# Half-group loads, adds and stores for the last groups of the combine tail, and a lighter GpSimd scatter loop

A Trainium2 kernel in raw Bass, reviewed for correctness before it was run.

## The reference

~~~python
import numpy as np
import jax
import jax.numpy as jnp
def _softmax(x, axis=-1):
    return jax.nn.softmax(x, axis=axis)
def _gelu(x):
    return jax.nn.gelu(x, approximate=True)
def _silu(x):
    return jax.nn.silu(x)
def _sigmoid(x):
    return jax.nn.sigmoid(x)
def _layernorm(x, axis=-1, eps=1e-05):
    m = jnp.mean(x, axis=axis, keepdims=True)
    v = jnp.var(x, axis=axis, keepdims=True)
    return (x - m) / jnp.sqrt(v + eps)
def _scatter_add(tgt, idx, src, axis=0):
    return tgt.at[idx].add(src)
def _segment_sum(src, seg, n):
    return jax.ops.segment_sum(src, seg, n)
kernel_name = 'mk_flamingo_gated_d1_seqx_r8_c4bdaf'
def setup_inputs(seed: int=0):
    np.random.seed(seed)
    _w = jnp.asarray
    def _rec_inputs():
        import jax
        import jax.numpy as jnp
        _rk = jax.random.key(seed)
        x = -0.0003929 + 0.9999 * jax.random.normal(jax.random.fold_in(_rk, 1), (64, 64, 128), jnp.float32)
        _lenS = 64 - jax.random.randint(jax.random.fold_in(_rk, 7), (64,), 0, max(1, 64 // 4) + 1, jnp.int32)
        _lenS2 = 64 - jax.random.randint(jax.random.fold_in(_rk, 8), (64,), 0, max(1, 64 // 4) + 1, jnp.int32)
        _ctx_1024P = jax.random.normal(jax.random.fold_in(_rk, 11), (64, 16, 128), jnp.float32)
        _ctx_1024c = jax.random.dirichlet(jax.random.fold_in(_rk, 511), 0.3 * jnp.ones((16,), jnp.float32), (64, 64))
        _ctx_1024t = jnp.einsum('bsk,bkd->bsd', _ctx_1024c, _ctx_1024P)
        _ctx_1024t = _ctx_1024t * jax.lax.rsqrt(jnp.mean(jnp.square(_ctx_1024t)) + 1e-12) * 0.953939
        ctx_1024 = 2.81802e-05 + 1.00001 * (_ctx_1024t + 0.3 * jax.random.normal(jax.random.fold_in(_rk, 611), (64, 64, 128), jnp.float32))
        _g = jax.random.normal(jax.random.fold_in(_rk, 9001), (2, 1), jnp.float32)
        _g = jnp.sign(_g) * jnp.maximum(jnp.abs(_g), 1.0) + (_g == 0) * 1.0
        g_xattn = _g[0]
        g_ffn = _g[1]
        return (x, ctx_1024, g_xattn, g_ffn)
    x, ctx_1024, g_xattn, g_ffn = _rec_inputs()
    def _L0_xattn_setup():
        import jax, jax.numpy as jnp
        import numpy as np
        B, L, D = (4, 512, 128)
        key = jax.random.key(seed)
        k1, k2 = jax.random.split(key)
        Q = jax.random.normal(k1, (B, L, D), dtype=jnp.float32)
        K = jax.random.normal(k2, (B, L, D), dtype=jnp.float32)
        return {'Q': Q, 'K': K}
    _L0_xattn_all = _L0_xattn_setup()
    _L0_xattn_in = {k: v for k, v in _L0_xattn_all.items() if k in ()}
    del _L0_xattn_all
    def _L0_ffn_setup():
        import jax, jax.numpy as jnp
        import numpy as np
        D_MODEL = 128
        N_EXPERTS = 8
        TOP_K = 2
        HIDDEN = 4 * D_MODEL
        key = jax.random.key(seed)
        ks = jax.random.split(key, 6)
        B, S = (2, 256)
        x = jax.random.normal(ks[0], (B, S, D_MODEL), dtype=jnp.float32)
        shared_w1 = jax.random.normal(ks[1], (HIDDEN, D_MODEL), dtype=jnp.float32) * 0.02
        shared_w2 = jax.random.normal(ks[2], (D_MODEL, HIDDEN), dtype=jnp.float32) * 0.02
        experts_w1 = jax.random.normal(ks[3], (N_EXPERTS, HIDDEN, D_MODEL), dtype=jnp.float32) * 0.02
        experts_w2 = jax.random.normal(ks[4], (N_EXPERTS, D_MODEL, HIDDEN), dtype=jnp.float32) * 0.02
        gate_w = jax.random.normal(ks[5], (N_EXPERTS, D_MODEL), dtype=jnp.float32) * 0.02
        return {'x': x, 'shared_w1': shared_w1, 'shared_w2': shared_w2, 'experts_w1': experts_w1, 'experts_w2': experts_w2, 'gate_w': gate_w}
    _L0_ffn_all = _L0_ffn_setup()
    _L0_ffn_in = {k: v for k, v in _L0_ffn_all.items() if k in ('shared_w1', 'shared_w2', 'experts_w1', 'experts_w2', 'gate_w')}
    del _L0_ffn_all
    return {'x': x, 'ctx_1024': ctx_1024, 'g_xattn': g_xattn, 'g_ffn': g_ffn, 'L0_ffn_shared_w1': _L0_ffn_in['shared_w1'], 'L0_ffn_shared_w2': _L0_ffn_in['shared_w2'], 'L0_ffn_experts_w1': _L0_ffn_in['experts_w1'], 'L0_ffn_experts_w2': _L0_ffn_in['experts_w2'], 'L0_ffn_gate_w': _L0_ffn_in['gate_w']}
def reference(x, ctx_1024, g_xattn, g_ffn, L0_ffn_shared_w1, L0_ffn_shared_w2, L0_ffn_experts_w1, L0_ffn_experts_w2, L0_ffn_gate_w):
    import jax
    import jax.numpy as jnp
    def _L0_xattn_ref(Q, K):
        import jax, jax.numpy as jnp
        import numpy as np
        B, L, D = (4, 512, 128)
        scores = jnp.einsum('btd,bsd->bts', K, K)
        Lq = Q.shape[1]
        mask = jnp.tril(jnp.ones((Lq, Lq), dtype=scores.dtype))
        scores = scores * mask[None, :, :]
        Q_proj = jnp.einsum('bts,bsd->btd', scores, Q)
        return Q + Q_proj
    def _L0_ffn_ref(x, shared_w1, shared_w2, experts_w1, experts_w2, gate_w):
        import jax, jax.numpy as jnp
        import numpy as np
        D_MODEL = 128
        N_EXPERTS = 8
        TOP_K = 2
        HIDDEN = 4 * D_MODEL
        B, S, D = x.shape
        T = B * S
        x_flat = x.reshape(T, D)
        shared = jnp.einsum('td,dh->th', x_flat, shared_w1.T)
        shared = jnp.einsum('th,hd->td', jax.nn.silu(shared), shared_w2.T)
        gate_logits = x_flat @ gate_w.T
        top_k_gates, top_k_idx = jax.lax.top_k(gate_logits, TOP_K)
        top_k_gates = jax.nn.softmax(top_k_gates, axis=1)
        gates = jnp.zeros((T, N_EXPERTS), dtype=x.dtype)
        gates = gates.at[jnp.arange(T)[:, None], top_k_idx].set(top_k_gates)
        h = jnp.einsum('td,ehd->teh', x_flat, experts_w1)
        expert_out = jnp.einsum('teh,edh->ted', jax.nn.silu(h), experts_w2)
        selected = jnp.einsum('ted,te->td', expert_out, gates)
        return (shared + selected).reshape(B, S, D)
    x = x + jnp.tanh(g_xattn[0]) * _L0_xattn_ref(_layernorm(x, axis=-1), ctx_1024)
    x = x + jnp.tanh(g_ffn[0]) * _L0_ffn_ref(_layernorm(x, axis=-1), L0_ffn_shared_w1, L0_ffn_shared_w2, L0_ffn_experts_w1, L0_ffn_experts_w2, L0_ffn_gate_w)
    return x
_drawn_inputs = setup_inputs
def setup_inputs(seed=0):
    import zlib
    import numpy as np
    out = dict(_drawn_inputs(seed))
    spreads = {}
    factors = {'L0_ffn_shared_w1': 24.876,
     'L0_ffn_shared_w2': 21.879,
     'L0_ffn_experts_w1': 32.011,
     'L0_ffn_experts_w2': 28.559,
     'L0_ffn_gate_w': 32.069}
    for name, (base, spread) in spreads.items():
        noise = np.random.default_rng([zlib.crc32(name.encode()), seed]).standard_normal(out[name].shape)
        drawn = base * np.exp(spread * noise) if base else spread * noise
        out[name] = jnp.asarray(drawn.astype(out[name].dtype))
    for name, factor in factors.items():
        out[name] = (out[name] * factor).astype(out[name].dtype)
    return out
~~~

## The kernel before

This version passed the check below.

Parts that the change does not touch are left out, as marked.

~~~python
import concourse.bass as bass
from concourse import mybir
from contextlib import ExitStack
def flamingo_gated_moe(nc, xP, ctxT, g_both, sw1T, sw2T, w1T, w2T, gateT, outP):
    f32 = mybir.dt.float32
    bf16 = mybir.dt.bfloat16
    i32 = mybir.dt.int32
    u32 = mybir.dt.uint32
    ALU = mybir.AluOpType
    ACT = mybir.ActivationFunctionType
    AX = mybir.AxisListType.X
    ds = bass.ds
    P = 128
    S = 64
    D = 128
    T = xP.shape[1]
    H = sw1T.shape[1]
    E = gateT.shape[1]
    K = 2
    TILES = T // P
    HC = H // P
    G = 4
    GROUPS = TILES // G
    GW = G * D
    EPS = 1e-5
    PARTS = 2
    GB = 4
    GC = 6
    PART_TILES = (TILES + GB * G, (GROUPS - GB) * G)
    KINDS = 4
    SEGMENTS = KINDS * E
    USED = (K * T + E * (P - 1)) // P
    PAIRS = -(-(PART_TILES[0] * P - E * (2 * P - 1)) // (2 * P))
    FULL = 2 * PAIRS
    FIRST_DONE = PART_TILES[0] + E - 1
    GC_DONE = FIRST_DONE + (GC - GB) * G
    SPARE = USED - K * TILES
    P_SHIFT = P.bit_length() - 1
    PADS = E + SPARE
    REGION = T + P
    ROW = D + 4
    ID, SECOND, GAP = D, D + 1, D + 2
    X_RING = 12
    W_RING = 8
    Y_RING = 8
    UP_SLOTS = 4
    H_SLOTS = 6
    UP_AHEAD = 3
    Y_SLOTS = 3
    SET = 4
    X_SETS = 3
    T_AHEAD = 6
    HELD = 12
    COMBINE_AT = FIRST_DONE + 3
    UNITS = 2 * HC
    UNTIL = (7, 15, 22, 29, 36, 43, 49, 55)
    sets = [range(max(0, a), min(USED, a + SET)) for a in range(FULL % SET - SET, USED, SET)]
    SETS = len(sets)
    set_of = {b: s for s, blocks in enumerate(sets) for b in blocks}
    set_from = {blocks[0]: s for s, blocks in enumerate(sets)}
    WEIGHTS = PAIRS + USED - FULL
# ... lines 62 to 67 left out
    LOADS = ((0, 1), (1, 2), (2, 4), (4, 6), (6, 8))
    load_of = [next(i for i, (a, b) in enumerate(LOADS) if a <= g < b) for g in range(GROUPS)]
    stack = ExitStack()
    with stack:
        def sb(name, shape, dt=f32):
            return stack.enter_context(nc.sbuf_tensor(name, shape, dt))
        def sem(name):
            return stack.enter_context(nc.semaphore(name))
        x_dram = nc.dram_tensor("expert_rows", ((E + 1) * REGION, ROW), f32, kind="Internal").ap()
        y_dram = nc.dram_tensor("y_rows", (K * T + PADS * P, D), f32, kind="Internal").ap()
# ... lines 78 to 110 left out
        unused = sb("unused", [P, 2])
        q = sb("q", [P, 2, GW])
        scores = sb("scores", [P, 2, GW])
        sT = sb("sT", [P, 2, HC, GW])
        top = sb("top", [P, TILES, 8])
        top_at = sb("top_at", [P, 2, G, 8], u32)
# ... lines 117 to 123 left out
        slot = sb("slot", [P, TILES, K], i32)
        second_at = sb("second_at", [P, (GROUPS - GB) * G])
        offset_at = sb("offset_at", [P, (GROUPS - GB) * G, E])
        offset = sb("offset", [P, (GROUPS - GB) * G])
        count = sb("count", [P, PARTS * E])
        count_gc = sb("count_gc", [P, E])
# ... lines 130 to 136 left out
        end_row = sb("end_row", [1, E], i32)
        passed = sb("passed", [P, (USED - FULL) * SEGMENTS])
        steps = sb("steps", [P, (USED - FULL) * SEGMENTS])
        gained = sb("gained", [1, (USED - FULL) * SEGMENTS])
        expert_of = sb("expert_of", [P, USED])
        row_f = sb("row_f", [1, USED])
# ... lines 143 to 155 left out
        bank = [stack.enter_context(nc.psum_tensor(f"bank{i}", [P, 512], f32)) for i in range(8)]
# ... lines 157 to 204 left out
        sup_psum = sem("sup_psum")
        sT_done = sem("sT_done")
        sdown_done = sem("sdown_done")
        shared_out = sem("shared_out")
        shared_done = sem("shared_done")
        x_loaded = [sem(f"x_loaded{j}") for j in range(X_RING)]
        scattered = [sem(f"scattered{j}") for j in range(Y_RING)]
        w1_in = [sem(f"w1_in{j}") for j in range(W_RING)]
        xT_psum = sem("xT_psum")
        xT_done = sem("xT_done")
        up_psum = sem("up_psum")
        hT_done = sem("hT_done")
        y_psum = sem("y_psum")
        y_done = sem("y_done")
        y_loaded = [[sem(f"y_loaded{k}_{g}") for g in range(GROUPS)] for k in range(K)]
        half_done = sem("half_done")
        out_done = sem("out_done")
        stored = sem("stored")
        def at_least(eng, semaphore, value):
            if value > 0:
                eng.wait_ge(semaphore, value)
        def last_of(s):
            return sets[s][-1] + 1
        def part_of(g, k):
            return 0 if k == 0 or g < GB else 1
        def group(g):
            return slice(g * GW, (g + 1) * GW)
        def tile(g, t):
            return slice(g * GW + t * D, g * GW + (t + 1) * D)
        def in_range(g):
            return 0 <= g < GROUPS
        def first(g):
            return g, 1
        def second(g):
            return g + 2, 0
        def units_of(step):
            return range(UNTIL[step - 1] if step else 0, UNTIL[step])
        block = stack.enter_context(nc.Block())
        @block.sync
        def _(sp):
            for i, (a, b) in enumerate(LOADS):
                if i == 2:
                    sp.wait_ge(x_in[1], 16)
                sp.dma_start(xres[:, a * GW:b * GW], xP[:, a * GW:b * GW]).then_inc(x_in[i], 16)
                if i >= 2:
                    sp.dma_start(kT[:, a * GW:b * GW], ctxT[:, a * GW:b * GW]).then_inc(ctx_in[i], 16)
                if i == 2:
                    sp.dma_start(sw1[:, :], sw1T).then_inc(sw_in, 16)
                    sp.dma_start(sw2[:, :], sw2T).then_inc(sw_in, 16)
            for half in range(2):
                cols = slice(half * E * H // 2, (half + 1) * E * H // 2)
                sp.dma_start(w2[:, cols], w2T[:, cols]).then_inc(w2_in, 16)
            sp.wait_ge(consts_ready, 3)
            sp.dma_start(x_dram[E * REGION:E * REGION + SPARE * P, :].rearrange("(i p) d -> p i d", p=P), pad[:, E:, :]).then_inc(padded_out, 16)
            end_reg = [sp.alloc_register(f"sp_end{i}") for i in range(2)]
            weight_reg = [sp.alloc_register(f"sp_weight{i}") for i in range(2)]
            row_reg = [sp.alloc_register(f"sp_row{i}") for i in range(2)]
            def fill_end(e):
                sp.reg_load(end_reg[e % 2], end_row[0:1, e:e + 1])
                at = sp.snap(end_reg[e % 2], min_val=e * REGION, max_val=e * REGION + T)
                sp.dma_start(x_dram[ds(at, P), :], pad[:, e, :]).then_inc(padded_out, 16)
            def load_w1(i):
                slot_w = i % W_RING
                b = first_of(i)
                sp.reg_load(weight_reg[i % 2], weight_at[0:1, b:b + 1])
                at = sp.snap(weight_reg[i % 2], min_val=0, max_val=(E - 1) * H)
                at_least(sp, up_psum, last_with(first_of(i - W_RING)) + 1 if i >= W_RING else 0)
                sp.dma_start(w1_ring[:, slot_w], w1T[:, ds(at, H)]).then_inc(w1_in[slot_w], 16)
            def load_x(s):
                at_least(sp, xT_psum, s - X_SETS + 1)
                at_least(sp, gap_done, s - X_SETS + 1)
                for i, b in enumerate(sets[s]):
                    j = s % X_SETS * SET + i
                    sp.reg_load(row_reg[i % 2], row_at[0:1, b:b + 1])
                    at = sp.snap(row_reg[i % 2], min_val=0, max_val=E * REGION + (SPARE - 1) * P)
                    sp.dma_start(x_ring[:, j], x_dram[ds(at, P), :]).then_inc(x_loaded[j], 16)
            def y_complete(until):
                for j in range(Y_RING):
                    sp.wait_ge(scattered[j], 16 * len(range(j, until, Y_RING)))
            def load_y(k, g):
                sp.dma_start((kT, nT)[k][:, group(g)], y_by_token[k][:, group(g)]).then_inc(y_loaded[k][g], 16)
            def store(g):
                sp.wait_ge(out_done, g + 1)
                sp.dma_start(outP[:, group(g)], xres[:, group(g)]).then_inc(stored, 16)
            sp.wait_ge(tables_done, 1)
            load_w1(0)
            load_w1(1)
            sp.wait_ge(x_scattered[0], 16 * PART_TILES[0])
            load_x(0)
            load_x(1)
            load_w1(2)
            load_w1(3)
            load_x(2)
            for i in range(4, W_RING):
                load_w1(i)
            sp.wait_ge(end_row_done, 1)
            early_y = [(k, g) for g in range(GB) for k in range(K)] + [(0, g) for g in range(GB, GROUPS)]
            for b in range(USED):
                if weights_of(b) + W_RING == PAIRS:
                    sp.wait_ge(tables_done, PARTS)
                if b == first_of(weights_of(b)) and weights_of(b) + W_RING < WEIGHTS:
                    load_w1(weights_of(b) + W_RING)
                if b < E:
                    fill_end(b)
                if b in set_from and set_from[b] + X_SETS < SETS:
                    if sets[set_from[b] + X_SETS][0] == FULL:
                        sp.wait_ge(padded_out, 16 * (E + 1))
                        sp.wait_ge(x_scattered[1], 16 * PART_TILES[1])
                    load_x(set_from[b] + X_SETS)
                if b == COMBINE_AT:
                    sp.wait_ge(shared_done, GROUPS)
                    y_complete(FIRST_DONE)
                if b >= COMBINE_AT:
                    for k, g in early_y[2 * (b - COMBINE_AT):2 * (b - COMBINE_AT + 1)]:
                        load_y(k, g)
                if 0 <= b - COMBINE_AT - 6 < GB:
                    store(b - COMBINE_AT - 6)
                if b == GC_DONE + 3:
                    y_complete(GC_DONE)
                    for g in range(GB, GC):
                        load_y(1, g)
            for g in range(GB, GC):
                store(g)
            y_complete(USED)
            for g in range(GC, GROUPS):
                load_y(1, g)
            for g in range(GC, GROUPS):
                store(g)
            sp.wait_ge(stored, 16 * GROUPS)
        @block.gpsimd
        def _(pool):
            step = [0]
            def chained(instruction):
                step[0] += 1
                instruction.then_inc(pool_steps, 1)
                pool.wait_ge(pool_steps, step[0])
            chained(pool.memset(minus_half[:, :], -0.5))
            chained(pool.memset(ident[:, :], 0.0))
            chained(pool.affine_select(out=ident[:, :], in_=ident[:, :], compare_op=ALU.not_equal, fill=1.0,
                                       base=0, pattern=[[-1, P]], channel_multiplier=1))
            chained(pool.memset(ident4[:, :, :], 0.0))
            chained(pool.affine_select(out=ident4[:, :, :], in_=ident4[:, :, :], compare_op=ALU.not_equal, fill=1.0,
                                       base=0, pattern=[[0, G], [-1, P]], channel_multiplier=1))
            chained(pool.memset(mask[:, :], 1.0))
            chained(pool.affine_select(out=mask[:, :], in_=mask[:, :], compare_op=ALU.is_ge, fill=0.0,
                                       base=0, pattern=[[1, P]], channel_multiplier=-1))
            chained(pool.affine_select(out=mask[:, S:P], in_=mask[:, S:P], compare_op=ALU.is_ge, fill=0.0,
                                       base=-S, pattern=[[0, P - S]], channel_multiplier=1))
            pool.memset(unused[:, 0:1], 0.0).then_inc(consts_ready, 1)
            def norm(slot_kind, done):
                slot, kind = slot_kind
                chained(pool.tensor_tensor(rstd[:, slot, kind], var_eps[:, slot, kind], minus_half[:, :], ALU.pow))
                pool.tensor_tensor(shift[:, slot, kind], neg_mean[:, slot, kind], rstd[:, slot, kind], ALU.mult).then_inc(done, 1)
            def norm1(g):
                pool.wait_ge(stats1_done, g + 1)
                norm(first(g), shift1_done)
# ... lines 361 to 390 left out
            def scatter_x(g, t, k):
                i = g * G + t
                pool.indirect_dma_start(out=x_dram[:, :],
                                        out_offset=bass.IndirectOffsetOnAxis(ap=slot[:, i, k:k + 1], axis=0),
                                        in_=n[:, i, :], in_offset=None).then_inc(x_scattered[part_of(g, k)], 16)
            def pause():
                chained(pool.memset(spacer[:, :], 0.0))
            norm1(0)
# ... lines 399 to 401 left out
            norm1(2)
            norm2(1)
            norm1(3)
            block_constants()
            for g in range(GROUPS):
                pool.wait_ge(slots_done, g + 1)
                for i, (t, k) in enumerate([(t, k) for t in range(G) for k in range(K) if part_of(g, k) == 0]):
                    scatter_x(g, t, k)
                    if i % 2 == 1 and g < GB:
                        pause()
            later = [(g, t) for g in range(GB, GROUPS) for t in range(G)]
            pool.wait_ge(slots_done, GROUPS + 1)
            for i, (g, t) in enumerate(later[:HELD]):
                scatter_x(g, t, 1)
                if i % 2 == 1:
                    pause()
            def scatter_y(b):
                j = b % Y_RING
                pool.wait_ge(y_done, b + 1)
                pool.indirect_dma_start(out=y_dram[:, :],
                                        out_offset=bass.IndirectOffsetOnAxis(ap=dest[:, b:b + 1], axis=0),
                                        in_=y[:, j], in_offset=None).then_inc(scattered[j], 16)
            for b in range(USED):
                scatter_y(b)
                if b % 4 == 3 and HELD + b // 4 < len(later):
                    g, t = later[HELD + b // 4]
                    scatter_x(g, t, 1)
                if b < FULL and b % 2 == 1:
                    pause()
        @block.scalar
        def _(act):
            act.dma_start(kT[:, 0:GW], ctxT[:, 0:GW]).then_inc(ctx_in[0], 16)
            act.dma_start(kT[:, GW:2 * GW], ctxT[:, GW:2 * GW]).then_inc(ctx_in[1], 16)
            act.dma_start(tanh_g[:, :], g_both).then_inc(g_in, 16)
            act.dma_start(gT[:, :], gateT).then_inc(gT_in, 16)
            act.preload_act_table(ACT.Silu)
            def centre_and_scale(g):
                slot, kind = first(g)
                if g < GROUPS // 2:
                    act.wait_ge(shift1_done, g + 1)
                else:
                    act.wait_ge(pairs_done, g // 2 - 1)
                at_least(act, attn_psum, g - 1)
                for t in range(G):
                    act.activation(q[:, g % 2, t * D:(t + 1) * D], xres[:, tile(g, t)], ACT.Identity,
                                   bias=shift[:, slot, kind, t:t + 1], scale=rstd[:, slot, kind, t:t + 1]).then_inc(q_done, 1)
            def normalise(g):
                slot, kind = second(g)
                if g < 2:
                    act.wait_ge(shift2_done, g + 1)
                else:
                    act.wait_ge(pairs_done, g // 2)
                for t in range(G):
                    act.activation(n[:, g * G + t, 0:D], xres[:, tile(g, t)], ACT.Identity,
                                   bias=shift[:, slot, kind, t:t + 1], scale=rstd[:, slot, kind, t:t + 1]).then_inc(n_done, 1)
            def evacuate_nT(g):
                act.wait_ge(nT_psum, g + 1)
                act.activation(nT[:, group(g)], ps_n[:, :], ACT.Copy).then_inc(nT_done, 1)
            def after_units(some):
                for u in some:
                    g, j = divmod(u, UNITS)
                    if j % 2 == 0 and in_range(g):
                        i = HC * g + j // 2
                        act.wait_ge(sup_psum, i + 1)
                        at_least(act, sdown_done, g - 1)
                        act.activation(sT[:, g % 2, j // 2], ps_sup[i % 2][:, :], ACT.Silu).then_inc(sT_done, 1)
                    if j == UNITS - 1 and in_range(g - 1):
                        act.wait_ge(sdown_done, g)
                        act.activation(shared[:, group(g - 1)], ps_so[(g - 1) % 2][:, :], ACT.Copy, scale=tanh_g[:, 1:2])\
# ... lines 471 to 480 left out
            for s in range(GROUPS):
                evacuate_nT(s)
                some = units_of(s)
                if s % 2 == 0:
# ... lines 485 to 488 left out
                    after_units(some[:4])
                    if s > 0 and in_range(s + 1):
                        normalise(s + 1)
                else:
# ... lines 493 to 499 left out
            def set_gates(s):
                act.wait_ge(gap_done, s + 1)
                cols = slice(sets[s][0], last_of(s))
                act.activation(tanh_gap[:, cols], gap[:, cols], ACT.Tanh, scale=0.5).then_inc(gate_done, 1)
                act.wait_ge(gate_done, 2 * s + 1)
                act.activation(gate[:, cols], tanh_gap[:, cols], ACT.Identity, bias=half_g[:, :], scale=half_g[:, :])\
                    .then_inc(gate_done, 1)
            def silu(b):
# ... lines 508 to 526 left out
        def _(dve):
# ... lines 528 to 532 left out
            def mean_variance(g, slot_kind, which, part_done):
                slot, kind = slot_kind
                for t in range(G):
                    dve.bn_stats(stats[:, which, g % 2, t, :], xres[:, tile(g, t)]).then_inc(part_done, 1)
                dve.wait_ge(part_done, G * (2 * g + 1))
                for t in range(G):
                    dve.bn_aggr(mv[:, slot, kind, t, :], stats[:, which, g % 2, t, :]).then_inc(part_done, 1)
                dve.wait_ge(part_done, G * (2 * g + 2))
            def for_power(slot_kind):
                slot, kind = slot_kind
                dve.tensor_scalar(neg_mean[:, slot, kind], mv[:, slot, kind, :, 0], -1.0, None, ALU.mult)
                return dve.tensor_scalar(var_eps[:, slot, kind], mv[:, slot, kind, :, 1], EPS, None, ALU.add)
            def statistics1(g):
                dve.wait_ge(x_in[load_of[g]], 16)
                mean_variance(g, first(g), 0, stats1_part)
            def norms(slots, kinds):
                out, var = rstd[:, slots, kinds], var_eps[:, slots, kinds]
                bits, sq = half_bits[:, :, kinds], square[:, :, kinds]
                chained(dve.tensor_scalar(var, mv[:, slots, kinds, :, 1], EPS, None, ALU.add))
                chained(dve.tensor_scalar(bits, var.bitcast(i32), 1, None, ALU.logical_shift_right))
                chained(dve.tensor_scalar(out.bitcast(i32), bits, -1.0, float(0x5f3759df), ALU.mult, ALU.add))
                for _ in range(3):
                    chained(dve.tensor_tensor(sq, out, out, ALU.mult))
                    chained(dve.scalar_tensor_tensor(out=sq, in0=sq, scalar=-0.5, in1=var, op0=ALU.mult, op1=ALU.mult))
                    chained(dve.scalar_tensor_tensor(out=out, in0=sq, scalar=1.5, in1=out, op0=ALU.add, op1=ALU.mult))
                return dve.scalar_tensor_tensor(out=shift[:, slots, kinds], in0=mv[:, slots, kinds, :, 0], scalar=-1.0,
                                                in1=out, op0=ALU.mult, op1=ALU.mult)
            def mask_scores(g):
# ... lines 561 to 567 left out
            def residual(g):
# ... lines 569 to 571 left out
                dve.scalar_tensor_tensor(out=xres[:, group(g)], in0=ps_q[:, :], scalar=tanh_g[:, 0:1],
                                         in1=xres[:, group(g)], op0=ALU.mult, op1=ALU.add).then_inc(x1_done, 1)
                dve.wait_ge(x1_done, g + 1)
                mean_variance(g, second(g), 1, stats2_part)
            def add_shared(g):
                dve.wait_ge(shared_out, g + 1)
                dve.tensor_tensor(xres[:, group(g)], xres[:, group(g)], shared[:, group(g)], ALU.add).then_inc(shared_done, 1)
            def choose(g):
                j = g % 2
# ... lines 581 to 611 left out
            def place(g):
# ... lines 613 to 617 left out
                dve.tensor_tensor(where[:, 0:apart], ps_pos[:, 0:apart * G].rearrange("p (e t) -> p e t", t=G),
                                  region_row[:, 0:apart].unsqueeze(2).to_broadcast([P, apart, G]), ALU.add).then_inc(pos_read, 1)
                dve.wait_ge(pos_read, g + 1)
                at = where[:, 0:apart].rearrange("p e t -> p t e")
# ... lines 622 to 628 left out
                else:
                    dve.tensor_reduce(slot[:, tiles, 0], placed[:, :, 0, :], AX, ALU.max).then_inc(slots_done, 1)
                    chained(dve.tensor_reduce(second_at[:, (g - GB) * G:(g - GB + 1) * G], placed[:, :, 1, :], AX, ALU.max))
            def count_rows():
                dve.wait_ge(consts_ready, 3)
                dve.wait_ge(count_psum, 1)
                chained(dve.tensor_copy(count[:, :], ps_pos[:, 0:PARTS * E]))
            def place_second():
                chained(dve.tensor_tensor(offset_at[:, :, :], pick[:, GB:, :, 1, :].rearrange("p g t e -> p (g t) e"),
                                          count[:, 0:E].unsqueeze(1).to_broadcast([P, (GROUPS - GB) * G, E]), ALU.mult))
                chained(dve.tensor_reduce(offset[:, :], offset_at[:, :, :], AX, ALU.add))
                dve.tensor_tensor(slot[:, GB * G:, 1], second_at[:, :], offset[:, :], ALU.add).then_inc(slots_done, 1)
            def whole_blocks(segments, shift):
                chained(dve.tensor_scalar(rows_i[:, segments], rows_i[:, segments], shift, shift, ALU.logical_shift_right,
                                          ALU.logical_shift_left))
                chained(dve.tensor_copy(rows[:, segments], rows_i[:, segments]))
            def look_up(lo, hi, segments):
# ... lines 646 to 650 left out
                chained(dve.tensor_tensor(as_table(steps), as_table(passed),
                                          expert_step[:, 0:segments].unsqueeze(1).to_broadcast([P, used, segments]), ALU.mult))
                chained(dve.tensor_reduce(expert_of[:, lo:hi], as_table(steps), AX, ALU.add))
                chained(dve.tensor_tensor(as_table(gained), as_table(passed)[0:1],
                                          gain[0:1, 0:segments].unsqueeze(1).to_broadcast([1, used, segments]), ALU.mult))
                chained(dve.tensor_reduce(row_f[:, lo:hi], as_table(gained), AX, ALU.add))
                chained(dve.tensor_tensor(row_at[:, lo:hi], row_f[:, lo:hi], block_start[0:1, lo:hi], ALU.add))
                dve.tensor_scalar(weight_at[:, lo:hi], expert_of[0:1, lo:hi], float(E - 1), float(H), ALU.min, ALU.mult)\
                    .then_inc(tables_done, 1)
            def tables_full():
                chained(dve.tensor_copy(rows_i[:, 0:E], count[:, 0:E]))
                whole_blocks(slice(0, E), P_SHIFT + 1)
                chained(dve.tensor_scalar(gain[:, 0:E], rows[:, 0:E], -1.0, float(REGION), ALU.mult, ALU.add))
                chained(dve.tensor_tensor_scan(upto[:, 0:E], ones_s[:, 0:E], rows[:, 0:E], 0.0, ALU.mult, ALU.add))
                look_up(0, FULL, E)
            def region_ends():
                first, total = slice(0, E), slice(2 * E, 3 * E)
                chained(dve.tensor_copy(until[:, first], count[:, 0:E]))
                chained(dve.tensor_tensor(until[:, E:2 * E], count[:, 0:E], count_gc[:, :], ALU.add))
                chained(dve.tensor_tensor(until[:, total], count[:, 0:E], count[:, E:], ALU.add))
                dve.tensor_tensor(end_row[:, :], until[0:1, total], region_row[0:1, 0:E], ALU.add).then_inc(end_row_done, 1)
            def tables_rest():
                chained(dve.tensor_scalar(rows_i[:, E:], until[:, :], float(P - 1), None, ALU.add))
                whole_blocks(slice(E, SEGMENTS), P_SHIFT)
                chained(dve.tensor_copy(length[:, 0:E], rows[:, 0:E]))
                chained(dve.tensor_tensor(length[:, E:], rows[:, E:], rows[:, 0:SEGMENTS - E], ALU.subtract))
                chained(dve.tensor_copy(starts[:, 0:E], region_row[:, 0:E]))
                chained(dve.tensor_tensor(starts[:, E:SEGMENTS], region_row[:, :], rows[:, 0:SEGMENTS - E], ALU.add))
                chained(dve.tensor_tensor(gain[:, :], starts[:, 1:], starts[:, 0:SEGMENTS], ALU.subtract))
                chained(dve.tensor_tensor(gain[:, :], gain[:, :], length[:, :], ALU.subtract))
                chained(dve.tensor_tensor_scan(upto[:, :], ones_s[:, :], length[:, :], 0.0, ALU.mult, ALU.add))
                look_up(FULL, USED, SEGMENTS)
            dve.memset(warm[:, :], 0.0).then_inc(warm_ready, 1)
            chained(dve.memset(restart[:, :, :], 1.0))
            chained(dve.memset(restart[:, :, 0:1], 0.0))
            chained(dve.memset(counted[:, 0, 0:E, 0:1], 0.0))
            chained(dve.memset(counted[:, GB % 2, E:, 0:1], 0.0))
            statistics1(0)
            for_power(first(0)).then_inc(stats1_done, 1)
# ... lines 690 to 702 left out
            for s in range(GROUPS):
# ... lines 704 to 713 left out
                else:
                    if in_range(s + 2):
                        residual(s + 2)
                    if in_range(s + 1):
                        norms(slice(s + 3, s + 5), slice(0, 2) if in_range(s + 3) else slice(0, 1)).then_inc(pairs_done, 1)
                    choose(s)
                    if in_range(s + 3):
# ... lines 721 to 726 left out
            def evacuate_xT(s):
# ... lines 728 to 730 left out
                dve.tensor_copy(xT[:, s % X_SETS, 0:blocks * P], ps_x[:, 0:blocks * P]).then_inc(xT_done, 1)
                cols = slice(sets[s][0], last_of(s))
                ring = slice(s % X_SETS * SET, s % X_SETS * SET + blocks)
                chained(dve.tensor_tensor(is_second[:, cols], x_ring[:, ring, SECOND], expert_of[:, cols], ALU.is_equal))
                chained(dve.scalar_tensor_tensor(out=dest[:, cols], in0=is_second[:, cols], scalar=float(T),
                                                 in1=x_ring[:, ring, ID], op0=ALU.mult, op1=ALU.add))
                chained(dve.tensor_scalar(side[:, cols], is_second[:, cols], -2.0, 1.0, ALU.mult, ALU.add))
                dve.tensor_tensor(gap[:, cols], side[:, cols], x_ring[:, ring, GAP], ALU.mult).then_inc(gap_done, 1)
            def add_first(g):
                dve.wait_ge(y_loaded[0][g], 16)
                dve.tensor_tensor(xres[:, group(g)], xres[:, group(g)], kT[:, group(g)], ALU.add).then_inc(half_done, 1)
            def add_second(g):
                dve.wait_ge(half_done, g + 1)
                dve.wait_ge(y_loaded[1][g], 16)
                dve.tensor_tensor(xres[:, group(g)], xres[:, group(g)], nT[:, group(g)], ALU.add).then_inc(out_done, 1)
            for b in range(-T_AHEAD, USED):
                if b + T_AHEAD in set_from:
                    evacuate_xT(set_from[b + T_AHEAD])
                    if set_from[b + T_AHEAD] == X_SETS - 1:
                        tables_rest()
                    if in_range(set_from[b + T_AHEAD] - 2):
                        add_shared(set_from[b + T_AHEAD] - 2)
                if COMBINE_AT + 3 <= b < COMBINE_AT + 3 + GB:
                    add_first(b - COMBINE_AT - 3)
                    add_second(b - COMBINE_AT - 3)
            for g in range(GB, GROUPS):
                add_first(g)
            for g in range(GB, GROUPS):
                add_second(g)
        @block.tensor
        def _(pe):
            def score(g):
                pe.wait_ge(ctx_in[load_of[g]], 16)
                if g == 0:
                    pe.wait_ge(consts_ready, 1)
                at_least(pe, scores_done, g)
                pe.matmul(ps_s[:, :], ident4[:, 0], ident4[:, :, :].rearrange("p t d -> p (t d)"), start=True, stop=False,
                          skip_group_check=True)
                for t in range(G):
                    k_t = kT[:, tile(g, t)]
                    last = pe.matmul(ps_s[:, t * P:(t + 1) * P], k_t, k_t, start=False, stop=(t == G - 1),
                                     skip_group_check=True)
                last.then_inc(s_psum, 1)
            def apply_scores(g):
                pe.wait_ge(scores_done, g + 1)
                at_least(pe, x1_done, g)
                for t in range(G):
                    pe.wait_ge(q_done, G * g + t + 1)
                    cols = slice(t * P, (t + 1) * P)
                    last = pe.matmul(ps_q[:, cols], scores[:, g % 2, cols], q[:, g % 2, cols], start=True, stop=True)
                last.then_inc(attn_psum, 1)
            def transpose_n(g):
                at_least(pe, nT_done, g)
                for t in range(G):
                    pe.wait_ge(n_done, G * g + t + 1)
                    last = pe.transpose(ps_n[:, t * P:(t + 1) * P], n[:, g * G + t, 0:D], ident[:, :])
                last.then_inc(nT_psum, 1)
            def logits(g):
# ... lines 789 to 792 left out
                for t in range(G):
                    last = pe.matmul(ps_logit[:, t * E:(t + 1) * E], nT[:, tile(g, t)], gT[:, :], start=True, stop=True)
                last.then_inc(logit_psum, 1)
            def positions(g):
                if g == 0:
                    pe.wait_ge(consts_ready, 2)
                pe.wait_ge(so_far_done, g + 1)
                apart = E if g < GB else PARTS * E
                out = ps_pos[:, 0:apart * G].rearrange("p (e t) -> p e t", t=G)
                pe.matmul(out, before[:, :], counted[:, g % 2, 0:apart, 1:], start=True, stop=False)
                last = pe.matmul(out, ones[:, :], so_far[:, g % 2, 0:apart, 0:G], start=False, stop=True)
                if g == GC - 1:
                    last = pe.matmul(ps_gc, ones[:, :], so_far[:, g % 2, E:, G], start=True, stop=True)
                last.then_inc(pos_psum, 1)
# ... lines 807 to 810 left out
            def shared_units(some):
                for u in some:
                    g, j = divmod(u, UNITS)
                    if j % 2 == 0 and in_range(g):
                        i = HC * g + j // 2
                        if i == 0:
                            pe.wait_ge(sw_in, 32)
                        at_least(pe, sT_done, i - 1)
                        pe.matmul(ps_sup[i % 2][:, :], sw1[:, j // 2 * P:(j // 2 + 1) * P], nT[:, group(g)],
                                  start=True, stop=True).then_inc(sup_psum, 1)
                    if j % 2 == 1 and in_range(g - 1):
                        t = j // 2
                        cols = slice(t * P, (t + 1) * P)
                        pe.wait_ge(sT_done, HC * g)
                        at_least(pe, shared_out, g - 2)
                        for c in range(HC):
                            last = pe.matmul(ps_so[(g - 1) % 2][:, cols], sT[:, (g - 1) % 2, c, cols], sw2[:, c * D:(c + 1) * D],
                                             start=(c == 0), stop=(c == HC - 1))
                        if t == G - 1:
# ... lines 830 to 843 left out
            for s in range(GROUPS):
                some = units_of(s)
                if s % 2 == 1 and in_range(s + 2):
                    apply_scores(s + 2)
                transpose_n(s)
                ahead = 0 if s == 0 or s % 2 == 1 and in_range(s + 3) else 1
                if s == 0:
                    keep_warm(4)
                elif s % 2 == 1 and in_range(s + 3):
                    score(s + 3)
                shared_units(some[:ahead])
                logits(s)
                if s % 2 == 0 and in_range(s + 3):
                    score(s + 3)
                rest = some[ahead:]
                if s % 2 == 0 and in_range(s + 2):
                    apply_scores(s + 2)
                early = 7 if s % 2 == 1 and in_range(s + 2) else 3
                shared_units(rest[:early])
                positions(s)
# ... lines 864 to 870 left out
            def transpose_rows(s):
                at_least(pe, xT_done, s)
                for i, b in enumerate(sets[s]):
                    j = s % X_SETS * SET + i
                    earlier = sum(1 for r in range(s % X_SETS, s, X_SETS) if len(sets[r]) > i)
# ... lines 876 to 881 left out
            def up(b):
# ... lines 883 to 887 left out
                i = first_of(w) - sets[s][0]
                width = 2 * P if b < FULL else P
                for j in range(H // width):
                    c = (b % 2) * (HC // 2) + j if b < FULL else j
# ... lines 892 to 931 left out
def kernel(**inputs):
# ... lines 933 to 935 left out
    P = 128
    x = np.asarray(inputs["x"])
    B, S, D = x.shape
    T = B * S
    w1, w2 = np.asarray(inputs["L0_ffn_experts_w1"]), np.asarray(inputs["L0_ffn_experts_w2"])
    sw1, sw2 = np.asarray(inputs["L0_ffn_shared_w1"]), np.asarray(inputs["L0_ffn_shared_w2"])
    E, H, _ = w1.shape
# ... lines 943 to 954 left out
    for name, a in laid_out.items():
        a = np.ascontiguousarray(a)
        arrays[f"in_{name}"] = a
        args.append(nc.dram_tensor(f"in_{name}", a.shape, mybir.dt.from_np(a.dtype), kind="ExternalInput").ap())
    out = nc.dram_tensor("out", (P, T), mybir.dt.float32, kind="ExternalOutput").ap()
# ... lines 960 to 963 left out
~~~

## The change

The tail of the kernel waits for the last expert rows, loads each token's second expert output, adds it to the residual and stores the result. The change cuts each of the last two groups into two column halves, so the Vector engine can add one half while the other is still arriving and the store of a half can start sooner. It also drops the spacer memsets between the row scatters in GpSimd's `for b in range(USED)` loop, so the scatters of that loop issue without pauses.

~~~diff
--- before.py
+++ after.py
@@ -228,8 +228,10 @@
         def part_of(g, k):
             return 0 if k == 0 or g < GB else 1
         def group(g):
             return slice(g * GW, (g + 1) * GW)
+        def halves(g):
+            return [slice(g * GW + i * GW // 2, g * GW + (i + 1) * GW // 2) for i in range(2)]
         def tile(g, t):
             return slice(g * GW + t * D, g * GW + (t + 1) * D)
         def in_range(g):
             return 0 <= g < GROUPS
@@ -280,8 +282,10 @@
                     sp.dma_start(x_ring[:, j], x_dram[ds(at, P), :]).then_inc(x_loaded[j], 16)
             def y_complete(until):
                 for j in range(Y_RING):
                     sp.wait_ge(scattered[j], 16 * len(range(j, until, Y_RING)))
+            def load_half(g, cols):
+                sp.dma_start(nT[:, cols], y_by_token[1][:, cols]).then_inc(y_loaded[1][g], 16)
             def load_y(k, g):
                 sp.dma_start((kT, nT)[k][:, group(g)], y_by_token[k][:, group(g)]).then_inc(y_loaded[k][g], 16)
             def store(g):
                 sp.wait_ge(out_done, g + 1)
@@ -326,12 +330,15 @@
             for g in range(GB, GC):
                 store(g)
             y_complete(USED)
             for g in range(GC, GROUPS):
-                load_y(1, g)
+                for cols in halves(g):
+                    load_half(g, cols)
             for g in range(GC, GROUPS):
-                store(g)
-            sp.wait_ge(stored, 16 * GROUPS)
+                for i, cols in enumerate(halves(g)):
+                    sp.wait_ge(out_done, GC + 2 * (g - GC) + i + 1)
+                    sp.dma_start(outP[:, cols], xres[:, cols]).then_inc(stored, 16)
+            sp.wait_ge(stored, 16 * (GC + 2 * (GROUPS - GC)))
         @block.gpsimd
         def _(pool):
             step = [0]
             def chained(instruction):
@@ -425,10 +432,8 @@
                 scatter_y(b)
                 if b % 4 == 3 and HELD + b // 4 < len(later):
                     g, t = later[HELD + b // 4]
                     scatter_x(g, t, 1)
-                if b < FULL and b % 2 == 1:
-                    pause()
         @block.scalar
         def _(act):
             act.dma_start(kT[:, 0:GW], ctxT[:, 0:GW]).then_inc(ctx_in[0], 16)
             act.dma_start(kT[:, GW:2 * GW], ctxT[:, GW:2 * GW]).then_inc(ctx_in[1], 16)
@@ -754,10 +759,15 @@
                     add_first(b - COMBINE_AT - 3)
                     add_second(b - COMBINE_AT - 3)
             for g in range(GB, GROUPS):
                 add_first(g)
-            for g in range(GB, GROUPS):
+            for g in range(GB, GC):
                 add_second(g)
+            for g in range(GC, GROUPS):
+                dve.wait_ge(half_done, g + 1)
+                for i, cols in enumerate(halves(g)):
+                    dve.wait_ge(y_loaded[1][g], 16 * (i + 1))
+                    dve.tensor_tensor(xres[:, cols], xres[:, cols], nT[:, cols], ALU.add).then_inc(out_done, 1)
         @block.tensor
         def _(pe):
             def score(g):
                 pe.wait_ge(ctx_in[load_of[g]], 16)
~~~

## The check

The check is the build for the chip, then a run in the instruction-level simulator with its race detector on. The run must end, and the outputs must be finite and agree with the reference within bounds. The ways it can end:

A. it passes
B. a data race: two accesses to the same memory (SBUF, PSUM or DRAM) that nothing orders, a PSUM bank conflict among them
C. a semaphore race: a wait that different increments can meet, or an increment or clear that is not ordered with a wait and can change what the wait sees
D. deadlock or hang: instructions wait on each other for ever, whether the build finds the cycle, the simulator stops, or the run times out
E. NaN or inf turns up in an output or on the way
F. wrong values: finite, but they differ from the reference by more than the check allows
G. a read of memory that was never written or still holds another tile's data, or an access out of bounds
H. the build refuses the kernel: no space, an operand or instruction that the hardware rules do not allow, or a check of the builder such as low-precision accumulation
I. the chip stops the program with an error

## The review, before the run

The sizes are T = 4096, TILES = 32, GROUPS = 8, GB = 4, GC = 6, USED = 71, FULL = 34 and COMBINE_AT = 58. The split path therefore covers groups 6 and 7, with 256 columns per half.

**Load semaphore, least trusted.** `load_half` issues two DMAs per group, both with `.then_inc(y_loaded[1][g], 16)`. They are issued back to back from `sp`, with no wait between them. The Vector engine then runs `dve.wait_ge(y_loaded[1][g], 16 * (i + 1))`, so for i = 0 it waits for 16 while up to 32 increments are in flight.

A DMA's 16 arrives as separate increments from engines that finish independently. The Trainium skill's DMA page says that completion is not FIFO per issuing engine. It also says that two in-flight DMAs on one semaphore can fill an intermediate count before the first has landed. Ten increments from the first half and six from the second also make 16. `nT[:, cols]` of the first half may then be read while its DMA is still writing. Even if each increment landed as a whole 16, the second DMA alone could satisfy the wait.

Nothing else orders the two loads. `y_complete(USED)` precedes both, and `half_done` concerns only the earlier add. The i = 1 wait for 32 is sound because 32 is the full count.

**How the old code avoided this.** Every visible DMA wait in the base is for a full count or is serialised:
- `x_in`, `ctx_in` and `y_loaded` had one semaphore per load.
- `sw_in` is waited at 32, its total.
- Reloads on `x_loaded[j]` are held by `at_least(sp, xT_psum, s - X_SETS + 1)`, and those on `w1_in` by `up_psum`.

The new 16-of-32 wait is the first visible partial count with both DMAs in flight.

**out_done.** Groups 0–3 and then 4–5 add one each, giving 6. Groups 6 and 7 add two each. The store waits `GC + 2 * (g - GC) + i + 1` evaluate to 7, 8, 9 and 10, in the order the Vector engine produces them. These are compute increments from one engine, so this is safe.

**stored.** There are four stores in the block loop (b = 64..67), two for groups 4–5, and four halves, ten in all. The wait is 16 * (6 + 4) = 160, the full count. Safe.

**half_done.** `add_first` runs for all groups in order, and the new loop waits for g + 1 before the halves. Safe.

**nT and kT reuse.** Loads start only after `sp.wait_ge(shared_done, GROUPS)`, as before. The halves cover exactly the columns of `group(g)`, with no overlap or gap. `y_by_token[1]` was already sliced by column, so a half slice is in range.

**xres.** Each half is added in place by the Vector engine and stored after its own `out_done`. The two halves are disjoint. Safe.

**Removed `pause()`.** `chained` counts in Python and waits for its own value, so dropping calls keeps `pool_steps` consistent. The pause ordered only a memset of `spacer`. Each scatter still waits for `y_done`. Blocks from 34 to 70 already ran without pauses, so that issue pattern had passed. Safe.

**Numerics and build.** The arithmetic is the same fp32 add over the same elements. No new tile, bank or semaphore is allocated.

**Which failure is reported first.** The fault is a wait that different increments can meet, so a semaphore race is the natural report. The same fault seen from memory is the unordered `nT` read, a data race. If the tool treated loads on one queue as completing in order, the kernel would pass.

A 0.19, B 0.12, C 0.63, D 0.01, E 0.01, F 0.02, G 0.01, H 0.01, I 0.00

Forecast: C.

## The result

The version failed with a semaphore race.

~~~text
SemaphoreRace: DVE (I-3447) waits for semaphore $203 y_loaded1_6 >= 16, which can be met by SP (I-1159) (incremented it to 16) and also by SP (I-1160) (incremented it to 32): on hardware the wait may pass after either.
~~~

## The repair

A later version passed the same check. Against the failing version:

~~~diff
--- before.py
+++ after.py
@@ -211,18 +211,19 @@
         scattered = [sem(f"scattered{j}") for j in range(Y_RING)]
         w1_in = [sem(f"w1_in{j}") for j in range(W_RING)]
         xT_psum = sem("xT_psum")
         xT_done = sem("xT_done")
         up_psum = sem("up_psum")
         hT_done = sem("hT_done")
         y_psum = sem("y_psum")
         y_done = sem("y_done")
         y_loaded = [[sem(f"y_loaded{k}_{g}") for g in range(GROUPS)] for k in range(K)]
+        half_loaded = [[sem(f"half_loaded{g}_{i}") for i in range(2)] for g in range(GC, GROUPS)]
         half_done = sem("half_done")
         out_done = sem("out_done")
         stored = sem("stored")
         def at_least(eng, semaphore, value):
             if value > 0:
                 eng.wait_ge(semaphore, value)
         def last_of(s):
             return sets[s][-1] + 1
         def part_of(g, k):
@@ -277,20 +278,20 @@
                 at_least(sp, gap_done, s - X_SETS + 1)
                 for i, b in enumerate(sets[s]):
                     j = s % X_SETS * SET + i
                     sp.reg_load(row_reg[i % 2], row_at[0:1, b:b + 1])
                     at = sp.snap(row_reg[i % 2], min_val=0, max_val=E * REGION + (SPARE - 1) * P)
                     sp.dma_start(x_ring[:, j], x_dram[ds(at, P), :]).then_inc(x_loaded[j], 16)
             def y_complete(until):
                 for j in range(Y_RING):
                     sp.wait_ge(scattered[j], 16 * len(range(j, until, Y_RING)))
-            def load_half(g, cols):
-                sp.dma_start(nT[:, cols], y_by_token[1][:, cols]).then_inc(y_loaded[1][g], 16)
+            def load_half(g, i, cols):
+                sp.dma_start(nT[:, cols], y_by_token[1][:, cols]).then_inc(half_loaded[g - GC][i], 16)
             def load_y(k, g):
                 sp.dma_start((kT, nT)[k][:, group(g)], y_by_token[k][:, group(g)]).then_inc(y_loaded[k][g], 16)
             def store(g):
                 sp.wait_ge(out_done, g + 1)
                 sp.dma_start(outP[:, group(g)], xres[:, group(g)]).then_inc(stored, 16)
             sp.wait_ge(tables_done, 1)
             load_w1(0)
             load_w1(1)
             sp.wait_ge(x_scattered[0], 16 * PART_TILES[0])
@@ -325,20 +326,20 @@
                     store(b - COMBINE_AT - 6)
                 if b == GC_DONE + 3:
                     y_complete(GC_DONE)
                     for g in range(GB, GC):
                         load_y(1, g)
             for g in range(GB, GC):
                 store(g)
             y_complete(USED)
             for g in range(GC, GROUPS):
-                for cols in halves(g):
-                    load_half(g, cols)
+                for i, cols in enumerate(halves(g)):
+                    load_half(g, i, cols)
             for g in range(GC, GROUPS):
                 for i, cols in enumerate(halves(g)):
                     sp.wait_ge(out_done, GC + 2 * (g - GC) + i + 1)
                     sp.dma_start(outP[:, cols], xres[:, cols]).then_inc(stored, 16)
             sp.wait_ge(stored, 16 * (GC + 2 * (GROUPS - GC)))
         @block.gpsimd
         def _(pool):
             step = [0]
             def chained(instruction):
@@ -759,19 +760,19 @@
                     add_first(b - COMBINE_AT - 3)
                     add_second(b - COMBINE_AT - 3)
             for g in range(GB, GROUPS):
                 add_first(g)
             for g in range(GB, GC):
                 add_second(g)
             for g in range(GC, GROUPS):
                 dve.wait_ge(half_done, g + 1)
                 for i, cols in enumerate(halves(g)):
-                    dve.wait_ge(y_loaded[1][g], 16 * (i + 1))
+                    dve.wait_ge(half_loaded[g - GC][i], 16)
                     dve.tensor_tensor(xres[:, cols], xres[:, cols], nT[:, cols], ALU.add).then_inc(out_done, 1)
         @block.tensor
         def _(pe):
             def score(g):
                 pe.wait_ge(ctx_in[load_of[g]], 16)
                 if g == 0:
                     pe.wait_ge(consts_ready, 1)
                 at_least(pe, scores_done, g)
                 pe.matmul(ps_s[:, :], ident4[:, 0], ident4[:, :, :].rearrange("p t d -> p (t d)"), start=True, stop=False,
~~~

## Which parts matter

Each of these was run through the same check:

- only the part of the repair at lines 220 to 220 (from `half_done = sem("half_done")`) of the failing version: failed with a semaphore race, as before
- the repair without its part at lines 768 to 768 (from `dve.wait_ge(y_loaded[1][g], 16 * (i + 1))`) of the failing version: deadlocked ("DeadlockException: Deadlock detected! / simulate(): machine quiescent with 7 timeline(s) still parked — deadlock: /   core 0 I-1164: parked on SemWait { wait: SyncWait { sync_type: semaphore, id: 210, ant_name: Some("out_done"), wait_mode: sem_ge_imm, wait_value: Some(7), wait_reg: None }, receive_overhead_ns: 0 }")

## Why

**The fault.** For groups 6 and 7 the sync queue issues two loads on one semaphore, through `sp.dma_start(nT[:, cols], y_by_token[1][:, cols]).then_inc(y_loaded[1][g], 16)`. Nothing stands between the two calls in `for cols in halves(g):`. The Vector engine then waits with `dve.wait_ge(y_loaded[1][g], 16 * (i + 1))`, so the first half waits for 16 while 32 are on their way.

**How the message comes about.** `y_loaded1_6` is `y_loaded[1][6]`. The calls of `load_y` with k = 1 cover only groups 0 to 5, so its only increments are the two half loads of group 6. In the run, I-1159 took it to 16 and I-1160 to 32. Its only wait for 16 is the one at g = 6, i = 0, so that is I-3447.

The wait is meant for the first load. The second load is ordered neither before nor after that wait, so its increments can meet it too. The Trainium skill's page "DMA: Bandwidth & Descriptors" says that the 16 counts engines which finish independently, so parts of both loads can add up to 16. The first add may then read `nT[:, cols]` before its load has landed. The wait for 32 at i = 1 is sound, because 32 needs both loads.

**What the repair does.** It declares `half_loaded`, one semaphore for each of the four half loads. Each load increments `half_loaded[g - GC][i]`, and the add waits for that one at 16. Each semaphore has a single load and is waited for at its full count, so 16 means that this half has landed. That is a cure: the ordering the add needs now exists.

**Which lines count.**
- The declaration alone changes nothing: that run failed with a semaphore race, as before.
- The Vector wait is necessary once the loads are moved. Without it the run deadlocked.
- No run leaves out only the lines of `load_half` and its call.

**The deadlock run, in code order.** SP issues the four half loads, which now increment `half_loaded`. It then waits for `out_done` at GC + 2 * 0 + 0 + 1 = 7, the value in the tool text. The Vector engine adds groups 4 and 5, which brings `out_done` to 6, and passes `half_done`. It then reaches the unchanged wait for `y_loaded[1][6]` at 16, ahead of the add that would make `out_done` 7. No instruction increments that semaphore any more. SP waits for the Vector engine, and the Vector engine waits for an increment that does not exist. It is a missing increment, not a cycle. The printed text names only SP's wait; the Vector engine's place follows from the code.

**What has nothing to do with it.** The repair leaves the dropped `pause()` calls, the half stores, the `out_done` values and the final `stored` count as they were, and the repaired version passed.

**What is not settled.** The message names group 6 only. Group 7 has the same pair of loads and the same wait, but no run reports it. Two other repairs would order the same accesses: waiting for 32 before both halves of a group, or a wait by SP for 16 between the two loads. Both would give up some overlap, and both are not run. No output values from the failing version are shown, and no timing.

## On a chip

Yes, it can do harm: the first half's add can read columns of `nT` that still hold the transposed activations from `evacuate_nT`, giving finite wrong output with no error. This rests on the code and on the Trainium skill's page "DMA: Bandwidth & Descriptors", which reports stale reads on trn2 when two DMAs in flight share one semaphore; no chip run of this kernel is shown.

## The review in hindsight

The review named the fault, the line and the letter. The deciding step was to count what could be in flight at the first wait: "so for i = 0 it waits for 16 while up to 32 increments are in flight". It then looked for anything else that orders the two loads and found neither `y_complete(USED)` nor `half_done` to do so. It also rightly cleared the i = 1 wait, `out_done`, `stored` and the dropped pauses; the repaired version replaced that wait, kept the other three and passed.

One sentence claims more than was shown: "Every visible DMA wait in the base is for a full count or is serialised". The list under it leaves out `scattered`. `y_complete(FIRST_DONE)` waits for 16 * 6 = 96 on `scattered[7]`, which ends at 16 * 8 = 128, so it is a partial count. The base passed, so something presumably serialises those scatters, but not in the lines printed. The comparison with the old waits was therefore incomplete, though the forecast did not depend on it.

## What to carry to other kernels

When one DMA is split into pieces so that work can start on the first, look at the semaphore before the slices: a wait for 16 on a semaphore that two unordered loads increment does not say which load has landed, or that either has. Give each piece in flight its own semaphore, or wait only for the full count. Move the increment and its wait together, since moving only the increment left this kernel deadlocked.
